# A change to a kernel

A Trainium2 kernel in raw Bass. Each change is traced through the code before it is run; then its result is given, and at the end why.

## The inputs

From the reference program:

~~~python
kernel_name = 'mk_sandwich_d1_jaxref_r8_2ba04a'
_drawn_inputs = setup_inputs
def setup_inputs(seed: int=0):
    np.random.seed(seed)
    _w = jnp.asarray
    def _L0_attn_setup():
        import jax, jax.numpy as jnp
        import numpy as np
        DIM = 512
        N_HEADS = 32
        N_KV_HEADS = 8
        HEAD_DIM = DIM // N_HEADS
        N_REP = N_HEADS // N_KV_HEADS
        THETA = 10000.0
        B, S = (4, 128)
        def _rope_cos_sin(seq_len):
            freqs = 1.0 / THETA ** (jnp.arange(0, HEAD_DIM, 2, dtype=jnp.float32) / HEAD_DIM)
            t = jnp.arange(seq_len, dtype=jnp.float32)
            ang = jnp.outer(t, freqs)
            return (jnp.cos(ang), jnp.sin(ang))
        def _apply_rope(x, cos, sin):
            xr = x[..., 0::2]
            xi = x[..., 1::2]
            c = cos[None, :, None, :]
            s = sin[None, :, None, :]
            out_r = xr * c - xi * s
            out_i = xr * s + xi * c
            return jnp.stack([out_r, out_i], axis=-1).reshape(x.shape)
        key = jax.random.key(seed)
        ks = jax.random.split(key, 5)
        sc = 1.0 / np.sqrt(DIM).astype(np.float32)
        x = jax.random.normal(ks[0], (B, S, DIM), jnp.float32)
        wq = jax.random.normal(ks[1], (DIM, N_HEADS * HEAD_DIM), jnp.float32) * sc
        wk = jax.random.normal(ks[2], (DIM, N_KV_HEADS * HEAD_DIM), jnp.float32) * sc
        wv = jax.random.normal(ks[3], (DIM, N_KV_HEADS * HEAD_DIM), jnp.float32) * sc
        wo = jax.random.normal(ks[4], (N_HEADS * HEAD_DIM, DIM), jnp.float32) * sc
        return {'x': x, 'wq': wq, 'wk': wk, 'wv': wv, 'wo': wo}
    _L0_attn_in = _L0_attn_setup()
    def _L0_ffn_setup():
        import jax, jax.numpy as jnp
        import numpy as np
        BATCH, TOK, DIM, OUT = (4, 256, 512, 512)
        E, R, TOP_K = (8, 16, 2)
        SCALING = 16.0 / R
        key = jax.random.key(seed)
        ks = jax.random.split(key, 6)
        return {'x': jax.random.normal(ks[0], (BATCH, TOK, DIM), dtype=jnp.float32), 'W_base': jax.random.normal(ks[1], (OUT, DIM), dtype=jnp.float32) / np.sqrt(DIM), 'b_base': jax.random.normal(ks[2], (OUT,), dtype=jnp.float32) * 0.01, 'W_gate': jax.random.normal(ks[3], (E, DIM), dtype=jnp.float32) * 0.01, 'A': jax.random.normal(ks[4], (E, R, DIM), dtype=jnp.float32) / np.sqrt(DIM), 'B': jax.random.normal(ks[5], (OUT, OUT // OUT * R * 0 + R), dtype=jnp.float32)[None].repeat(E, 0) * 0.0 + jax.random.normal(ks[5], (E, OUT, R), dtype=jnp.float32) * 0.02}
    _L0_ffn_in = _L0_ffn_setup()
    _d = {'L0_attn_x': _L0_attn_in['x'], 'L0_attn_wq': _L0_attn_in['wq'], 'L0_attn_wk': _L0_attn_in['wk'], 'L0_attn_wv': _L0_attn_in['wv'], 'L0_attn_wo': _L0_attn_in['wo'], 'L0_ffn_W_base': _L0_ffn_in['W_base'], 'L0_ffn_b_base': _L0_ffn_in['b_base'], 'L0_ffn_W_gate': _L0_ffn_in['W_gate'], 'L0_ffn_A': _L0_ffn_in['A'], 'L0_ffn_B': _L0_ffn_in['B']}
    _x0 = _d['L0_attn_x']
    _d['L0_attn_x'] = jax.random.normal(jax.random.fold_in(jax.random.key(seed), 1), (4, 256, 512), dtype=_x0.dtype)
    del _x0
    return _d
def setup_inputs(seed=0):
    import zlib
    import numpy as np
    out = dict(_drawn_inputs(seed))
    spreads = {}
    factors = {'L0_ffn_b_base': 8.0}
    for name, (base, spread) in spreads.items():
        noise = np.random.default_rng([zlib.crc32(name.encode()), seed]).standard_normal(out[name].shape)
        drawn = base * np.exp(spread * noise) if base else spread * noise
        out[name] = jnp.asarray(drawn.astype(out[name].dtype))
    for name, factor in factors.items():
        out[name] = (out[name] * factor).astype(out[name].dtype)
    return out
~~~

## The kernel

This version passes the check below. Parts that the changes do not touch are left out, as marked.

~~~python
import math
from contextlib import ExitStack
import numpy as np
import concourse.bass as bass
from concourse import mybir
F32 = mybir.dt.float32
F32R = mybir.dt.float32r
BF16 = mybir.dt.bfloat16
U32 = mybir.dt.uint32
ALU = mybir.AluOpType
ACT = mybir.ActivationFunctionType
AX = mybir.AxisListType
P = 128
BATCH, SEQ, DIM = 4, 256, 512
HEADS, KV_HEADS, HEAD_DIM = 32, 8, 16
REP = HEADS // KV_HEADS
FREQS = HEAD_DIM // 2
EXPERTS, RANK = 8, 16
EPS = 1e-5
TOKENS = BATCH * SEQ
TILES = TOKENS // P
KC = DIM // P
HALF = TOKENS // 2
GROUP_KV = 4
GROUP_HEADS = GROUP_KV * REP
GROUPS = BATCH * KV_HEADS // GROUP_KV
UNITS = BATCH * KV_HEADS
PARTS = 3
MAX_PARTS = 2
RUNS = ((0, 3), (3, 2), (5, 1))
TERMS = 6
SROWS = TERMS * HEAD_DIM
TROWS = SROWS + MAX_PARTS
RING = 5
PRING = 8
ST_LAG = 9
MAX_LAG = 6
PV_LAG = 14
STEPS = 4 * (GROUPS - 1) + PV_LAG + 3
MAX_STEP = {4 * gi + MAX_LAG - (gi == GROUPS - 1): gi for gi in range(GROUPS)}
LOADS = {7: 4, 15: 5, 18: 6, 22: 7}
VECTOR_OUT = 5
EARLY = {UNITS + ST_LAG - 1: 0, STEPS - 2: 1}
EARLY_OUT = {UNITS + 3: 0, UNITS + ST_LAG: 1}
VECTOR_ATTN = {UNITS: 0, UNITS + 4: 1}
SPREADS = {21: (0,), 25: (1,), UNITS + 1: (2, 3), 37: (4,), 41: (5,), 45: (6,), 49: (7,)}
POWER_TILE = 2
ROPE_3 = {0: 1, 1: 2}
MATMULS_4 = (1, 1, 1, 1, 1)
ROTATE_4, SPLIT_HIGH_4, SPLIT_MIDDLE_4, WRITE_4 = 5, 10, 12, 14
SPLIT_WEIGHTS = {15 + j: j for j in range(8)}
CAT = DIM + EXPERTS * RANK + EXPERTS
CATH = CAT // 2
YB = DIM - CATH
MASKED = -(2.0 ** 127)
def build(nc, x, wq, wk, wv, wo, wcat, lora_b, bias, tables, ident, maskq, iota, out):
    ctx = ExitStack()
    with ctx:
        place = {}
        def sb(name, shape, dt=F32):
            place[name] = nc.sbuf_base
            return ctx.enter_context(nc.sbuf_tensor(name, shape, dt))
        def over(name, shape, region, column):
            return nc.alloc_sbuf_tensor_at(name, shape, F32R, offset=place[region] + 4 * column)
        def sem(name):
            return ctx.enter_context(nc.semaphore(name))
# ... lines 67 to 71 left out
        tab_sb = region_c[:, 3072:4096].rearrange("p (a n) -> p a n", a=4)
        parts = region_c[:, 4096:7168].bitcast(BF16).rearrange("p (a i s n) -> p a i s n", a=2, i=2, s=PARTS)
# ... lines 74 to 89 left out
        kst = sb("kst", [P, RING, GROUP_KV, SEQ], BF16)
# ... lines 91 to 114 left out
        rope_t = region_a[:, 4096:8192].rearrange("p (a b n) -> p a b n", a=2, b=4)
        rot = region_a[:, 8192:10240].rearrange("p (a b n) -> p a b n", a=2, b=2)
        resid = region_a[:, 10240:12288].rearrange("p (a b n) -> p a b n", a=2, b=2)
        probs = region_a[:, :].rearrange("p (u a n) -> p u a n", u=PRING, a=3)
        region_b = sb("region_b", [P, RING * 2048])
        qst = region_b[:, :].bitcast(BF16).rearrange("p (s h n) -> p s h n", s=RING, h=GROUP_HEADS)
# ... lines 121 to 129 left out
        out_sb = region_b[:, 5632:6656].rearrange("p (a n) -> p a n", a=2)
        ps = ctx.enter_context(nc.psum_tensor("ps", [P, 8, 512], F32))
        q_scr = nc.dram_tensor("q_scr", [2, BATCH, PARTS * HEAD_DIM, GROUP_HEADS, SEQ], BF16, kind="Internal").ap()
        k_scr = nc.dram_tensor("k_scr", [2, SROWS, KV_HEADS, HALF], BF16, kind="Internal").ap()
        r_scr = nc.dram_tensor("r_scr", [GROUPS, 64, 64], F32, kind="Internal").ap()
        x_loaded = [sem(f"x_loaded{t}") for t in range(TILES)]
        ident_loaded = sem("ident_loaded")
# ... lines 137 to 151 left out
        proj_psum = sem("proj_psum")
        v_psum = sem("v_psum")
        v_ready = sem("v_ready")
        rope_mul = sem("rope_mul")
        rot_r = sem("rot_r")
        rot_i = sem("rot_i")
        part_h = sem("part_h")
        resid1 = [sem("resid1_r"), sem("resid1_i")]
        part_m = sem("part_m")
        part_l = [sem("part_l_r"), sem("part_l_i")]
        late_copied = sem("late_copied")
        late_multiplied = sem("late_multiplied")
        late_rotated = sem("late_rotated")
        late_left = sem("late_left")
        late_low = sem("late_low")
        scr_written = [sem(f"scr_written{i}") for i in range(5)]
        k_written = [sem(f"k_written{i}") for i in range(2)]
        qk_loaded = [sem(f"qk_loaded{i}") for i in range(RING)]
        s0_psum = sem("s0_psum")
        s12_psum = sem("s12_psum")
        s0_free = sem("s0_free")
# ... lines 173 to 215 left out
        SETS = [(0, 0), "K", (0, 1), (1, 0), (1, 1)]
        SET_BANKS = [(2, 3), (4, 5), (6, 7), (2, 3), (4, 5)]
        set_of = {s: i for i, s in enumerate(SETS)}
        WRITES_Q, WRITES_K = 16 * 2 * PARTS, 16 * 2 * len(RUNS)
        LOADS_QK = 16 * (len(RUNS) + 1)
        quarters = [(w[:, j, :], h[:, j, :], l[:, j, :]) for w, h, l in ((wo_sb, wo_h, wo_l), (wcat_sb, wcat_h, wcat_l))
                    for j in range(4)]
        def wait_o(engine, count):
            late = count - 2 * VECTOR_OUT
            engine.wait_ge(o_ready[late > 0], late if late > 0 else count)
        def copy_o(engine, copy, gi, qt):
            engine.wait_ge(o_psum, 2 * gi + qt + 1)
            if gi >= 2 and qt == 0:
                engine.wait_ge(den_loaded[(gi - 2) % 4], 16 * ((gi - 2) // 4 + 1))
                engine.wait_ge(num_loaded[(gi - 2) % 4], 64 * ((gi - 2) // 4 + 1))
            copy(o_sb[:, gi % 2, :, qt * P:(qt + 1) * P], ps[:, 6 + qt, :].rearrange("p (r n) -> p r n", r=REP))\
                .then_inc(o_ready[gi >= VECTOR_OUT], 1)
        def store_half(engine, half):
            t, cols = TILES - 1, slice(half * DIM // 2, (half + 1) * DIM // 2)
            engine.wait_ge(last_ready, half + 1)
            engine.dma_start(out[t * P:(t + 1) * P, cols], out_sb[:, t % 2, cols]).then_inc(last_stored[half], 16)
        block = ctx.enter_context(nc.Block())
        @block.sync
        def _(sp):
            sp.dma_start(x_sb[:, 0, :], x[0:P, :]).then_inc(x_loaded[0], 16)
# ... lines 241 to 256 left out
            def write_q(i):
                half, g = SETS[i]
                dst = q_scr[g, 2 * half:2 * half + 2].rearrange("b (s i f) h n -> s i (f h) b n", s=PARTS, i=2)
                for part in range(PARTS):
                    for ri in range(2):
                        if part == 0:
                            sp.wait_ge(part_h, 2 * i + 1 + ri)
                        elif part == 1:
                            sp.wait_ge(part_m, 2 * i + 1 + ri)
                        elif i == 4:
                            sp.wait_ge(late_low, ri + 1)
                        else:
                            sp.wait_ge(part_l[ri], i + 1)
                        sp.dma_start(dst[part, ri], parts[:, i % 2, ri, part, :].rearrange("p (b n) -> p b n", b=2))\
                            .then_inc(scr_written[i], 16)
            def write_k(part, half):
                i = set_of["K"]
                first, count = RUNS[part]
                dst = k_scr[half].rearrange("(s i f) h n -> i (f h) s n", s=TERMS, i=2)
                for ri in range(2):
                    if part == 0:
                        sp.wait_ge(part_h, 2 * i + 1 + ri)
                    elif part == 1:
                        sp.wait_ge(part_m, 2 * i + 1 + ri)
                    else:
                        sp.wait_ge(part_l[ri], i + 1)
                    rows = parts[half * 64:half * 64 + 64, i % 2, ri, part:part + 1, :]
                    sp.dma_start(dst[ri, :, first:first + count, :], rows.broadcast_to([64, count, HALF]))\
                        .then_inc(k_written[half], 16)
            def wait_ring(gi):
                if gi >= RING:
                    sp.wait_ge(t_psum, 2 * GROUP_KV * (gi - RING + 1))
                elif gi >= 2:
                    sp.wait_ge(xnt_psum, TILES)
            def load_q(gi):
                b, g = divmod(gi, 2)
                sp.wait_ge(scr_written[set_of[b // 2, g]], WRITES_Q)
                wait_ring(gi)
                for first, count in RUNS:
                    sp.dma_start(qst[first * HEAD_DIM:(first + count) * HEAD_DIM, gi % RING, :, :],
                                 q_scr[g, b, 0:count * HEAD_DIM, :, :]).then_inc(qk_loaded[gi % RING], 16)
            def load_k(gi):
                b, g = divmod(gi, 2)
                sp.wait_ge(k_written[b // 2], WRITES_K)
                wait_ring(gi)
                sp.dma_start(kst[0:SROWS, gi % RING, :, :],
                             k_scr[b // 2, :, g * GROUP_KV:(g + 1) * GROUP_KV, (b % 2) * SEQ:(b % 2 + 1) * SEQ])\
                    .then_inc(qk_loaded[gi % RING], 16)
            def stack_max(gi):
                sp.wait_ge(mrow_ready, gi + 1)
                for part in range(MAX_PARTS):
                    sp.dma_start(qst[SROWS + part:SROWS + part + 1, gi % RING, :, :],
                                 mrow[part * GROUP_HEADS:(part + 1) * GROUP_HEADS, gi % 2, :])\
                        .then_inc(mrow_stacked[gi % 2], 16)
# ... lines 311 to 321 left out
            def store_rden(gi):
                sp.wait_ge(rden_ready, gi + 1)
                sp.dma_start(r_scr[gi], rden_pk[64 * (gi % 2):64 * (gi % 2) + 64, :]).then_inc(rden_stored[gi % 2], 16)
            def spread_rden(gi):
# ... lines 326 to 330 left out
                sp.dma_start(rden_bc[64 * g:64 * g + 64, :],
                             src.unsqueeze(0).broadcast_to([HEAD_DIM, GROUP_KV, REP * SEQ])).then_inc(rden_loaded[gi % 4], 16)
            write_q(0)
            load_q(0)
            load_q(2)
            for part in range(PARTS):
                for half in range(2):
                    write_k(part, half)
            load_k(0)
            load_k(1)
            write_q(2)
            load_q(1)
            load_k(2)
            load_k(3)
            load_q(3)
# ... lines 346 to 369 left out
        def _(pool):
# ... lines 371 to 373 left out
            pool.wait_ge(pool_const, 2)
            pool.memset(v_aug[:, :, :, HEAD_DIM:HEAD_DIM + 1], 1.0).then_inc(pool_const, 1)
            pool.wait_ge(pool_const, 3)
            pool.memset(kst[SROWS:TROWS, :, :, :], 1.0).then_inc(pool_const, 1)
            pool.wait_ge(pool_const, 4)
            for i in range(len(SETS) - 1):
                a = i % 2
                pool.wait_ge(rope_mul, i + 1)
                if i >= 2:
                    pool.wait_ge(part_l[1], i - 1)
                    pool.wait_ge(part_h, 2 * (i - 2) + 2)
                pool.tensor_tensor(rot[:, a, 1, :], rope_t[:, a, 2, :], rope_t[:, a, 3, :], ALU.add).then_inc(rot_i, 1)
                pool.wait_ge(rot_i, i + 1)
                pool.wait_ge(part_h, 2 * i + 2)
                pool.tensor_tensor(resid[:, a, 1, :], rot[:, a, 1, :], parts[:, a, 1, 0, :], ALU.subtract)\
                    .then_inc(resid1[1], 1)
                pool.wait_ge(resid1[1], i + 1)
                pool.wait_ge(part_m, 2 * i + 2)
                pool.tensor_tensor(parts[:, a, 1, 2, :], resid[:, a, 1, :], parts[:, a, 1, 1, :], ALU.subtract)\
                    .then_inc(part_l[1], 1)
            def rotate_late():
                cos, sin = (tab_sb[:, j, :].unsqueeze(1).broadcast_to([P, 2, SEQ]) for j in range(2))
                re, im = (late_set[:, i, :].rearrange("p (b n) -> p b n", b=2) for i in range(2))
                pool.wait_ge(late_copied, 2)
                for j, (val, table) in enumerate(((re, cos), (im, sin), (re, sin), (im, cos))):
                    pool.tensor_tensor(late_mul[:, j, :].rearrange("p (b n) -> p b n", b=2), val, table, ALU.mult)\
                        .then_inc(late_multiplied, 1)
                for i, op in enumerate((ALU.subtract, ALU.add)):
                    pool.wait_ge(late_multiplied, 2 * i + 2)
                    pool.tensor_tensor(late_rot[:, i, :], late_mul[:, 2 * i, :], late_mul[:, 2 * i + 1, :], op)\
                        .then_inc(late_rotated, 1)
# ... lines 405 to 421 left out
            def attn_low_part(b):
                pool.wait_ge(attn_high, b + 1)
                pool.wait_ge(attn_low, b)
                pool.tensor_tensor(attn_l[:, b, :], attn_t[:, b, :], attn_h[:, b % 2, :].bitcast(F32), ALU.subtract)\
                    .then_inc(attn_low, 1)
# ... lines 427 to 478 left out
        def _(act):
            act.wait_ge(pool_const, 1)
            def bring_table(k, t):
                nc.scalar.activation(unused[:, k, t:t + 1], eps_sb[:, 0:1], (ACT.Exp, ACT.Sqrt)[k])
            bring_table(1, TILES)
            def sqrt(k, t):
                act.wait_ge(var_ready[k], t + 1)
                nc.scalar.activation(std[:, k, t:t + 1], mv[:, k, t, 1:2], ACT.Sqrt, bias=eps_sb[:, 0:1])\
                    .then_inc(std_ready[k], 1)
            def copy_xnt(t):
                act.wait_ge(xnt_psum, t + 1)
                nc.scalar.copy(xn_t[:, :, t * P:(t + 1) * P], ps[:, t % 2, :].rearrange("p (c n) -> p c n", c=KC))\
                    .then_inc(xnt_ready, 1)
            def split_high(i):
                a = i % 2
                for ri, ready in enumerate((rot_r, rot_i)):
                    if i == 4:
                        act.wait_ge(late_rotated, ri + 1)
                    else:
                        act.wait_ge(ready, i + 1)
                    if i >= 2:
                        if SETS[i - 2] == "K":
                            act.wait_ge(k_written[0], WRITES_K)
                            act.wait_ge(k_written[1], WRITES_K)
                        else:
                            act.wait_ge(scr_written[i - 2], WRITES_Q)
                    nc.scalar.copy(parts[:, a, ri, 0, :], (late_rot if i == 4 else rot[:, a])[:, ri, :])\
                        .then_inc(part_h, 1)
            def split_middle(i):
                a = i % 2
                for ri in range(2):
                    if i == 4:
                        act.wait_ge(late_left, ri + 1)
                    else:
                        act.wait_ge(resid1[ri], i + 1)
                    nc.scalar.copy(parts[:, a, ri, 1, :], late_resid[ri] if i == 4 else resid[:, a, ri, :])\
                        .then_inc(part_m, 1)
            def copy_v(g):
                act.wait_ge(v_psum, g + 1)
                act.wait_ge(pool_const, 3)
                for i in range(4):
                    last = nc.scalar.copy(v_aug[:, 4 * g + i, :, 0:HEAD_DIM],
                                          ps[:, 6 + g, i * P:(i + 1) * P].rearrange("p (h d) -> p h d", d=HEAD_DIM))
                last.then_inc(v_ready, 1)
# ... lines 523 to 535 left out
            copy_v(1)
            for i in range(1, 4):
                split_high(i)
                split_middle(i)
            def normalise(k, t, dst, src, ready):
                nc.scalar.activation(dst, src, ACT.Identity, scale=rstd[:, k, t:t + 1],
                                     bias=nmr[:, k, t:t + 1]).then_inc(ready, 1)
            def attn_high_part(b):
                act.wait_ge(attn_ready, b + 1)
# ... lines 545 to 589 left out
            for n in range(STEPS):
                u = n - ST_LAG
                if 0 <= u < UNITS:
                    act.wait_ge(t_psum, 2 * u + 1)
                    if u == 0:
                        act.wait_ge(proj_psum, len(SETS))
                        act.wait_ge(v_psum, 2)
                    if u == 2:
                        act.wait_ge(rot_r, 4)
                        act.wait_ge(rot_i, 4)
                    if u == 5:
                        act.wait_ge(part_l[0], 4)
                        act.wait_ge(part_l[1], 4)
                    if u >= PRING:
                        act.wait_ge(o_psum, 2 * ((u - PRING) // 4 + 1))
                    nc.scalar.activation(probs[:, u % PRING, 0, :], ps[:, 3, :], ACT.Exp,
                                         scale=float(HEAD_DIM) ** -0.5).then_inc(exp_done, 1)
                    act.wait_ge(t_psum, 2 * u + 2)
                    nc.scalar.activation(probs[:, u % PRING, 1:3, :], ps[:, 4:6, :], ACT.Exp,
# ... lines 609 to 619 left out
                if n in SPLIT_WEIGHTS:
                    j = SPLIT_WEIGHTS[n]
                    if j == 0:
                        act.wait_ge(late_loaded, 80)
                    if j == 4:
                        act.wait_ge(scr_written[3], WRITES_Q)
                        act.wait_ge(scr_written[4], WRITES_Q)
                    whole, high, low = quarters[j]
                    nc.scalar.copy(high, whole).then_inc(weight_high, 1)
                if n == ROTATE_4:
                    act.wait_ge(proj_psum, len(SETS))
                    for i in range(2):
                        nc.scalar.copy(late_set[:, i, :], ps[:, SET_BANKS[4][i], :]).then_inc(late_copied, 1)
                if n == SPLIT_HIGH_4:
                    split_high(4)
# ... lines 635 to 644 left out
        def _(dve):
            chained = [0]
            def link(*instructions):
                for ins in instructions:
                    ins.then_inc(dve_chain, 1)
                chained[0] += len(instructions)
                dve.wait_ge(dve_chain, chained[0])
            def ln_stats(k, t, src):
                link(nc.vector.bn_stats(stats[:, k, t, :], src))
                nc.vector.bn_aggr(mv[:, k, t, :], stats[:, k, t, :]).then_inc(var_ready[k], 1)
# ... lines 655 to 662 left out
            def ln_apply(k, t, dst, src):
                return nc.vector.tensor_scalar(dst, src, mv[:, k, t, 0:1], rstd[:, k, t:t + 1],
                                               ALU.subtract, ALU.mult)
            def input_norm(t):
                ln_scale(0, t)
                ln_apply(0, t, xn_sb[:, t, :], x_sb[:, t, :]).then_inc(xn_ready, 1)
# ... lines 669 to 677 left out
            nc.vector.tensor_copy(mask_bf[:, :, :], mask_f[:, :].unsqueeze(1).broadcast_to([P, REP, P]))\
                .then_inc(bf_const, 1)
            dve.wait_ge(tab_loaded, 16)
            def rope(i, step):
                a = i % 2
                if step == 0:
                    tab = 2 if SETS[i] == "K" else 0
                    cos, sin = (tab_sb[:, tab + j, :].unsqueeze(1).broadcast_to([P, 2, SEQ]) for j in range(2))
                    re, im = (ps[:, bank, :].rearrange("p (b n) -> p b n", b=2) for bank in SET_BANKS[i])
                    dve.wait_ge(proj_psum, i + 1)
                    if i >= 2:
                        dve.wait_ge(rot_r, i - 1)
                        dve.wait_ge(rot_i, i - 1)
                    for j, (val, table) in enumerate(((re, cos), (im, sin), (re, sin), (im, cos))):
                        last = nc.vector.tensor_tensor(rope_t[:, a, j, :].rearrange("p (b n) -> p b n", b=2), val,
                                                       table, ALU.mult)
                    last.then_inc(rope_mul, 1)
                elif step == 1:
                    dve.wait_ge(rope_mul, i + 1)
                    if i >= 2:
                        dve.wait_ge(part_l[0], i - 1)
                    nc.vector.tensor_tensor(rot[:, a, 0, :], rope_t[:, a, 0, :], rope_t[:, a, 1, :], ALU.subtract)\
                        .then_inc(rot_r, 1)
                    dve.wait_ge(part_h, 2 * i + 1)
                    nc.vector.tensor_tensor(resid[:, a, 0, :], rot[:, a, 0, :], parts[:, a, 0, 0, :], ALU.subtract)\
                        .then_inc(resid1[0], 1)
                else:
                    dve.wait_ge(resid1[0], i + 1)
                    dve.wait_ge(part_m, 2 * i + 1)
                    nc.vector.tensor_tensor(parts[:, a, 0, 2, :], resid[:, a, 0, :], parts[:, a, 0, 1, :],
                                            ALU.subtract).then_inc(part_l[0], 1)
            for i in range(3):
                for step in range(3):
                    rope(i, step)
            rope(3, 0)
            def invert(gi):
                rows = slice(64 * (gi % 2), 64 * (gi % 2) + 64)
                dve.wait_ge(den_loaded[gi % 4], 16 * (gi // 4 + 1))
                if gi >= 2:
                    dve.wait_ge(rden_stored[gi % 2], 16 * (gi // 2))
                nc.vector.reciprocal(rden_pk[rows, :], den_pk[rows, :]).then_inc(rden_ready, 1)
            def divide_and_split(b):
                for g in range(2):
# ... lines 721 to 816 left out
            for n in range(STEPS):
# ... lines 818 to 827 left out
                if k == 0 and 1 <= gi <= GROUPS:
# ... lines 829 to 832 left out
                        dve.wait_ge(mt_psum, gi - 1)
                    link(nc.vector.tensor_copy(high, full))
                    nc.vector.tensor_tensor(low, full, high, ALU.subtract).then_inc(nmax_split, 1)
                if n in ROPE_3:
                    rope(3, ROPE_3[n])
                gi, r = divmod(n - PV_LAG, 4)
                if r in (0, 2) and VECTOR_OUT <= gi < GROUPS:
                    copy_o(dve, nc.vector.tensor_copy, gi, r // 2)
# ... lines 841 to 853 left out
        def _(pe):
# ... lines 855 to 863 left out
            def project(i, first=0, count=2 * KC):
                if i >= 3:
                    pe.wait_ge(rope_mul, i - 2)
                if SETS[i] == "K":
                    pe.wait_ge(wk_loaded, 16)
                    pe.wait_ge(xnt_ready, TILES)
                    for ri in range(2):
                        for c in range(KC):
                            for half in range(2):
                                last = nc.tensor.matmul(ps[64 * half:64 * half + 64, SET_BANKS[i][ri], :],
                                                        wk_sb[:, c, 64 * ri:64 * ri + 64],
                                                        xn_t[:, c, half * HALF:(half + 1) * HALF],
                                                        start=(c == 0), stop=(c == KC - 1))
                else:
                    half, g = SETS[i]
                    pe.wait_ge(wq_loaded[g], 16)
                    if i == 2:
                        pe.wait_ge(v_ready, 2)
                    pe.wait_ge(xnt_ready, 4 * half + 4)
                    for m in range(first, first + count):
                        ri, c = divmod(m, KC)
                        col = (2 * g + ri) * P
                        last = nc.tensor.matmul(ps[:, SET_BANKS[i][ri], :], wq_sb[:, c, col:col + P],
                                                xn_t[:, c, half * HALF:(half + 1) * HALF],
                                                start=(c == 0), stop=(c == KC - 1))
                if first + count == 2 * KC:
                    last.then_inc(proj_psum, 1)
            def project_v(t):
                pe.wait_ge(wv_loaded, 16)
                pe.wait_ge(xnt_ready, t + 1)
                for c in range(KC):
                    last = nc.tensor.matmul(ps[:, 6 + t // 4, (t % 4) * P:(t % 4 + 1) * P],
                                            xn_t[:, c, t * P:(t + 1) * P], wv_sb[:, c, :],
                                            start=(c == 0), stop=(c == KC - 1))
                if t % 4 == 3:
                    last.then_inc(v_psum, 1)
            def turn_and_project_v(first):
                for t in range(first, first + 4):
                    turn_x(t)
                    if t > first:
                        project_v(t - 1)
                project_v(first + 3)
            turn_and_project_v(0)
            project(0)
            turn_and_project_v(4)
            for i in range(1, 4):
                project(i)
            project(4, 0, 2 * KC - sum(MATMULS_4))
            def scores(n):
                gi, k = divmod(n, GROUP_KV)
                slot = gi % RING
                if k == 0:
                    pe.wait_ge(qk_loaded[slot], LOADS_QK * (gi // RING + 1))
                if n == 0:
                    pe.wait_ge(bf_const, 2)
                    pe.wait_ge(v_ready, 2)
                    pe.wait_ge(rope_mul, 4)
                    pe.wait_ge(pool_const, 4)
                else:
                    pe.wait_ge(s0_free, n)
                gj, r = divmod(n - MAX_LAG - 1, 4)
                if r == 0 and 0 <= gj < GROUPS:
                    pe.wait_ge(mrow_ready, gj + 1)
                nc.tensor.matmul(ps[:, 0, :], ident_bf[:, :], mask_bf[:, :, :].rearrange("p r k -> p (r k)"),
                                 start=True, stop=False, skip_group_check=True)
                for r in range(REP):
                    h = k * REP + r
                    last = nc.tensor.matmul(ps[:, 0, r * P:(r + 1) * P], qst[0:SROWS, slot, h, 0:P],
                                            kst[0:SROWS, slot, k, 0:P], start=False, stop=(r == REP - 1),
                                            skip_group_check=True)
                last.then_inc(s0_psum, 1)
            def scores_more(n):
                gi, k = divmod(n, GROUP_KV)
                slot = gi % RING
                if n >= 1:
                    pe.wait_ge(s12_free, n)
                nc.tensor.matmul(ps[:, 2, :], ident_bf[:, :], mask_bf[:, :, :].rearrange("p r k -> p (r k)"),
                                 start=True, stop=False, skip_group_check=True)
                for r in range(REP):
                    h = k * REP + r
# ... lines 944 to 955 left out
            def scores_t(u):
# ... lines 957 to 959 left out
                    pe.wait_ge(mrow_stacked[gi % 2], 16 * MAX_PARTS * (gi // 2 + 1))
                if u == 0:
                    pe.wait_ge(late_copied, 2)
                for j, (kt, qt) in enumerate(((0, 0), (0, 1), (1, 1))):
                    if u >= 1 and j < 2:
                        pe.wait_ge(exp_done, 2 * u - 1 + j)
                    last = nc.tensor.matmul(ps[:, 3 + j, :], kst[0:TROWS, slot, k, kt * P:(kt + 1) * P],
# ... lines 967 to 1091 left out
def kernel(L0_attn_x, L0_attn_wq, L0_attn_wk, L0_attn_wv, L0_attn_wo, L0_ffn_W_base, L0_ffn_b_base, L0_ffn_W_gate,
# ... lines 1093 to 1095 left out
    def arr(a):
        return np.asarray(a)
# ... lines 1098 to 1104 left out
    arrays = {
# ... lines 1106 to 1108 left out
        "iota": np.tile(np.arange(EXPERTS, dtype=np.float32), (P, 1)),
# ... lines 1110 to 1112 left out
    args = [nc.dram_tensor(n, a.shape, mybir.dt.from_np(a.dtype), kind="ExternalInput").ap() for n, a in arrays.items()]
    out = nc.dram_tensor("out", [TOKENS, DIM], F32, kind="ExternalOutput").ap()
# ... lines 1115 to 1118 left out
~~~

## The check

Each version is built for the chip and then run in the instruction-level simulator with its race detector on. The run must end, and the outputs must be finite and agree with the reference within bounds. A version can fail by a data race, a semaphore race, a deadlock, NaN or inf, wrong values, a read of memory that it has not written, or a refusal by the build. The simulator fills memory that was never written with NaN and refuses most reads of bytes that still belong to an earlier tile.

## Change 1, to the kernel above

~~~diff
--- before.py
+++ after.py
@@ -45,8 +45,7 @@
 VECTOR_ATTN = {UNITS: 0, UNITS + 4: 1}
 SPREADS = {21: (0,), 25: (1,), UNITS + 1: (2, 3), 37: (4,), 41: (5,), 45: (6,), 49: (7,)}
 POWER_TILE = 2
-ROPE_3 = {0: 1, 1: 2}
-MATMULS_4 = (1, 1, 1, 1, 1)
+MATMULS_4 = (2, 2, 2, 1, 1)
 ROTATE_4, SPLIT_HIGH_4, SPLIT_MIDDLE_4, WRITE_4 = 5, 10, 12, 14
 SPLIT_WEIGHTS = {15 + j: j for j in range(8)}
 CAT = DIM + EXPERTS * RANK + EXPERTS
@@ -130,7 +129,7 @@
         out_sb = region_b[:, 5632:6656].rearrange("p (a n) -> p a n", a=2)
         ps = ctx.enter_context(nc.psum_tensor("ps", [P, 8, 512], F32))
         q_scr = nc.dram_tensor("q_scr", [2, BATCH, PARTS * HEAD_DIM, GROUP_HEADS, SEQ], BF16, kind="Internal").ap()
-        k_scr = nc.dram_tensor("k_scr", [2, SROWS, KV_HEADS, HALF], BF16, kind="Internal").ap()
+        k_scr = nc.dram_tensor("k_scr", [BATCH, PARTS, HEAD_DIM, KV_HEADS, SEQ], BF16, kind="Internal").ap()
         r_scr = nc.dram_tensor("r_scr", [GROUPS, 64, 64], F32, kind="Internal").ap()
         x_loaded = [sem(f"x_loaded{t}") for t in range(TILES)]
         ident_loaded = sem("ident_loaded")
@@ -152,13 +151,13 @@
         proj_psum = sem("proj_psum")
         v_psum = sem("v_psum")
         v_ready = sem("v_ready")
+        real_mul = sem("real_mul")
         rope_mul = sem("rope_mul")
-        rot_r = sem("rot_r")
-        rot_i = sem("rot_i")
+        rotated = [[sem(f"rotated{i}_{h}") for h in "ri"] for i in range(4)]
         part_h = sem("part_h")
-        resid1 = [sem("resid1_r"), sem("resid1_i")]
+        left = [[sem(f"left{i}_{h}") for h in "ri"] for i in range(4)]
         part_m = sem("part_m")
-        part_l = [sem("part_l_r"), sem("part_l_i")]
+        part_l = [[sem(f"part_l{i}_{h}") for h in "ri"] for i in range(4)]
         late_copied = sem("late_copied")
         late_multiplied = sem("late_multiplied")
         late_rotated = sem("late_rotated")
@@ -166,6 +165,7 @@
         late_low = sem("late_low")
         scr_written = [sem(f"scr_written{i}") for i in range(5)]
         k_written = [sem(f"k_written{i}") for i in range(2)]
+        second_half = sem("second_half")
         qk_loaded = [sem(f"qk_loaded{i}") for i in range(RING)]
         s0_psum = sem("s0_psum")
         s12_psum = sem("s12_psum")
@@ -216,8 +216,8 @@
         SETS = [(0, 0), "K", (0, 1), (1, 0), (1, 1)]
         SET_BANKS = [(2, 3), (4, 5), (6, 7), (2, 3), (4, 5)]
         set_of = {s: i for i, s in enumerate(SETS)}
-        WRITES_Q, WRITES_K = 16 * 2 * PARTS, 16 * 2 * len(RUNS)
-        LOADS_QK = 16 * (len(RUNS) + 1)
+        WRITES = 16 * 2 * PARTS
+        LOADS_QK = 16 * 2 * len(RUNS)
         quarters = [(w[:, j, :], h[:, j, :], l[:, j, :]) for w, h, l in ((wo_sb, wo_h, wo_l), (wcat_sb, wcat_h, wcat_l))
                     for j in range(4)]
         def wait_o(engine, count):
@@ -234,6 +234,18 @@
             t, cols = TILES - 1, slice(half * DIM // 2, (half + 1) * DIM // 2)
             engine.wait_ge(last_ready, half + 1)
             engine.dma_start(out[t * P:(t + 1) * P, cols], out_sb[:, t % 2, cols]).then_inc(last_stored[half], 16)
+        def write_k(engine, part, half):
+            i = set_of["K"]
+            dst = k_scr[2 * half:2 * half + 2, part].rearrange("b (i f) h n -> i (f h) b n", i=2)
+            for ri in range(2):
+                if part == 0:
+                    engine.wait_ge(part_h, 2 * i + 1 + ri)
+                elif part == 1:
+                    engine.wait_ge(part_m, 2 * i + 1 + ri)
+                else:
+                    engine.wait_ge(part_l[i][ri], 1)
+                rows = parts[64 * half:64 * half + 64, i % 2, ri, part, :].rearrange("p (b n) -> p b n", b=2)
+                engine.dma_start(dst[ri], rows).then_inc(k_written[half], 16)
         block = ctx.enter_context(nc.Block())
         @block.sync
         def _(sp):
@@ -266,42 +278,30 @@
                         elif i == 4:
                             sp.wait_ge(late_low, ri + 1)
                         else:
-                            sp.wait_ge(part_l[ri], i + 1)
+                            sp.wait_ge(part_l[i][ri], 1)
                         sp.dma_start(dst[part, ri], parts[:, i % 2, ri, part, :].rearrange("p (b n) -> p b n", b=2))\
                             .then_inc(scr_written[i], 16)
-            def write_k(part, half):
-                i = set_of["K"]
-                first, count = RUNS[part]
-                dst = k_scr[half].rearrange("(s i f) h n -> i (f h) s n", s=TERMS, i=2)
-                for ri in range(2):
-                    if part == 0:
-                        sp.wait_ge(part_h, 2 * i + 1 + ri)
-                    elif part == 1:
-                        sp.wait_ge(part_m, 2 * i + 1 + ri)
-                    else:
-                        sp.wait_ge(part_l[ri], i + 1)
-                    rows = parts[half * 64:half * 64 + 64, i % 2, ri, part:part + 1, :]
-                    sp.dma_start(dst[ri, :, first:first + count, :], rows.broadcast_to([64, count, HALF]))\
-                        .then_inc(k_written[half], 16)
             def wait_ring(gi):
                 if gi >= RING:
                     sp.wait_ge(t_psum, 2 * GROUP_KV * (gi - RING + 1))
                 elif gi >= 2:
                     sp.wait_ge(xnt_psum, TILES)
-            def load_q(gi):
+            def load_q(gi, heads=slice(0, GROUP_HEADS), loaded=None):
                 b, g = divmod(gi, 2)
-                sp.wait_ge(scr_written[set_of[b // 2, g]], WRITES_Q)
+                sp.wait_ge(scr_written[set_of[b // 2, g]], WRITES)
                 wait_ring(gi)
                 for first, count in RUNS:
-                    sp.dma_start(qst[first * HEAD_DIM:(first + count) * HEAD_DIM, gi % RING, :, :],
-                                 q_scr[g, b, 0:count * HEAD_DIM, :, :]).then_inc(qk_loaded[gi % RING], 16)
+                    sp.dma_start(qst[first * HEAD_DIM:(first + count) * HEAD_DIM, gi % RING, heads, :],
+                                 q_scr[g, b, 0:count * HEAD_DIM, heads, :]).then_inc(loaded or qk_loaded[gi % RING], 16)
             def load_k(gi):
                 b, g = divmod(gi, 2)
-                sp.wait_ge(k_written[b // 2], WRITES_K)
+                sp.wait_ge(k_written[b // 2], WRITES)
                 wait_ring(gi)
-                sp.dma_start(kst[0:SROWS, gi % RING, :, :],
-                             k_scr[b // 2, :, g * GROUP_KV:(g + 1) * GROUP_KV, (b % 2) * SEQ:(b % 2 + 1) * SEQ])\
-                    .then_inc(qk_loaded[gi % RING], 16)
+                for part, (first, count) in enumerate(RUNS):
+                    rows = k_scr[b, part, :, g * GROUP_KV:(g + 1) * GROUP_KV, :].rearrange("r h n -> r (h n)")
+                    sp.dma_start(kst[first * HEAD_DIM:(first + count) * HEAD_DIM, gi % RING, :, :],
+                                 rows.unsqueeze(0).broadcast_to([count, HEAD_DIM, GROUP_KV * SEQ]))\
+                        .then_inc(qk_loaded[gi % RING], 16)
             def stack_max(gi):
                 sp.wait_ge(mrow_ready, gi + 1)
                 for part in range(MAX_PARTS):
@@ -334,12 +334,12 @@
             load_q(0)
             load_q(2)
             for part in range(PARTS):
-                for half in range(2):
-                    write_k(part, half)
+                write_k(sp, part, 0)
             load_k(0)
             load_k(1)
             write_q(2)
-            load_q(1)
+            load_q(1, slice(0, GROUP_HEADS // 2))
+            load_q(1, slice(GROUP_HEADS // 2, GROUP_HEADS), second_half)
             load_k(2)
             load_k(3)
             load_q(3)
@@ -376,21 +376,28 @@
             pool.wait_ge(pool_const, 3)
             pool.memset(kst[SROWS:TROWS, :, :, :], 1.0).then_inc(pool_const, 1)
             pool.wait_ge(pool_const, 4)
-            for i in range(len(SETS) - 1):
+            for i in (0, 2, 3):
                 a = i % 2
+                halves = (1,) if i < 3 else (0, 1)
                 pool.wait_ge(rope_mul, i + 1)
                 if i >= 2:
-                    pool.wait_ge(part_l[1], i - 1)
+                    pool.wait_ge(part_l[i - 2][1], 1)
                     pool.wait_ge(part_h, 2 * (i - 2) + 2)
-                pool.tensor_tensor(rot[:, a, 1, :], rope_t[:, a, 2, :], rope_t[:, a, 3, :], ALU.add).then_inc(rot_i, 1)
-                pool.wait_ge(rot_i, i + 1)
-                pool.wait_ge(part_h, 2 * i + 2)
-                pool.tensor_tensor(resid[:, a, 1, :], rot[:, a, 1, :], parts[:, a, 1, 0, :], ALU.subtract)\
-                    .then_inc(resid1[1], 1)
-                pool.wait_ge(resid1[1], i + 1)
-                pool.wait_ge(part_m, 2 * i + 2)
-                pool.tensor_tensor(parts[:, a, 1, 2, :], resid[:, a, 1, :], parts[:, a, 1, 1, :], ALU.subtract)\
-                    .then_inc(part_l[1], 1)
+                if i == 3:
+                    pool.wait_ge(part_l[i - 2][0], 1)
+                    pool.tensor_tensor(rot[:, a, 0, :], rope_t[:, a, 0, :], rope_t[:, a, 1, :], ALU.subtract)\
+                        .then_inc(rotated[i][0], 1)
+                pool.tensor_tensor(rot[:, a, 1, :], rope_t[:, a, 2, :], rope_t[:, a, 3, :], ALU.add).then_inc(rotated[i][1], 1)
+                for ri in halves:
+                    pool.wait_ge(rotated[i][ri], 1)
+                    pool.wait_ge(part_h, 2 * i + 1 + ri)
+                    pool.tensor_tensor(resid[:, a, ri, :], rot[:, a, ri, :], parts[:, a, ri, 0, :], ALU.subtract)\
+                        .then_inc(left[i][ri], 1)
+                for ri in halves:
+                    pool.wait_ge(left[i][ri], 1)
+                    pool.wait_ge(part_m, 2 * i + 1 + ri)
+                    pool.tensor_tensor(parts[:, a, ri, 2, :], resid[:, a, ri, :], parts[:, a, ri, 1, :], ALU.subtract)\
+                        .then_inc(part_l[i][ri], 1)
             def rotate_late():
                 cos, sin = (tab_sb[:, j, :].unsqueeze(1).broadcast_to([P, 2, SEQ]) for j in range(2))
                 re, im = (late_set[:, i, :].rearrange("p (b n) -> p b n", b=2) for i in range(2))
@@ -491,17 +498,17 @@
                     .then_inc(xnt_ready, 1)
             def split_high(i):
                 a = i % 2
-                for ri, ready in enumerate((rot_r, rot_i)):
+                for ri in range(2):
                     if i == 4:
                         act.wait_ge(late_rotated, ri + 1)
                     else:
-                        act.wait_ge(ready, i + 1)
+                        act.wait_ge(rotated[i][ri], 1)
                     if i >= 2:
                         if SETS[i - 2] == "K":
-                            act.wait_ge(k_written[0], WRITES_K)
-                            act.wait_ge(k_written[1], WRITES_K)
+                            act.wait_ge(k_written[0], WRITES)
+                            act.wait_ge(k_written[1], WRITES)
                         else:
-                            act.wait_ge(scr_written[i - 2], WRITES_Q)
+                            act.wait_ge(scr_written[i - 2], WRITES)
                     nc.scalar.copy(parts[:, a, ri, 0, :], (late_rot if i == 4 else rot[:, a])[:, ri, :])\
                         .then_inc(part_h, 1)
             def split_middle(i):
@@ -510,7 +517,7 @@
                     if i == 4:
                         act.wait_ge(late_left, ri + 1)
                     else:
-                        act.wait_ge(resid1[ri], i + 1)
+                        act.wait_ge(left[i][ri], 1)
                     nc.scalar.copy(parts[:, a, ri, 1, :], late_resid[ri] if i == 4 else resid[:, a, ri, :])\
                         .then_inc(part_m, 1)
             def copy_v(g):
@@ -536,7 +543,12 @@
             copy_v(1)
             for i in range(1, 4):
                 split_high(i)
+                if SETS[i] == "K":
+                    write_k(act, 0, 1)
                 split_middle(i)
+                if SETS[i] == "K":
+                    write_k(act, 1, 1)
+                    write_k(act, 2, 1)
             def normalise(k, t, dst, src, ready):
                 nc.scalar.activation(dst, src, ACT.Identity, scale=rstd[:, k, t:t + 1],
                                      bias=nmr[:, k, t:t + 1]).then_inc(ready, 1)
@@ -592,14 +604,16 @@
                 if 0 <= u < UNITS:
                     act.wait_ge(t_psum, 2 * u + 1)
                     if u == 0:
-                        act.wait_ge(proj_psum, len(SETS))
+                        act.wait_ge(proj_psum, 2 * len(SETS))
                         act.wait_ge(v_psum, 2)
                     if u == 2:
-                        act.wait_ge(rot_r, 4)
-                        act.wait_ge(rot_i, 4)
+                        for ri in range(2):
+                            act.wait_ge(rotated[2][ri], 1)
+                            act.wait_ge(rotated[3][ri], 1)
                     if u == 5:
-                        act.wait_ge(part_l[0], 4)
-                        act.wait_ge(part_l[1], 4)
+                        for ri in range(2):
+                            act.wait_ge(part_l[2][ri], 1)
+                            act.wait_ge(part_l[3][ri], 1)
                     if u >= PRING:
                         act.wait_ge(o_psum, 2 * ((u - PRING) // 4 + 1))
                     nc.scalar.activation(probs[:, u % PRING, 0, :], ps[:, 3, :], ACT.Exp,
@@ -622,12 +636,12 @@
                     if j == 0:
                         act.wait_ge(late_loaded, 80)
                     if j == 4:
-                        act.wait_ge(scr_written[3], WRITES_Q)
-                        act.wait_ge(scr_written[4], WRITES_Q)
+                        act.wait_ge(scr_written[3], WRITES)
+                        act.wait_ge(scr_written[4], WRITES)
                     whole, high, low = quarters[j]
                     nc.scalar.copy(high, whole).then_inc(weight_high, 1)
                 if n == ROTATE_4:
-                    act.wait_ge(proj_psum, len(SETS))
+                    act.wait_ge(proj_psum, 2 * len(SETS))
                     for i in range(2):
                         nc.scalar.copy(late_set[:, i, :], ps[:, SET_BANKS[4][i], :]).then_inc(late_copied, 1)
                 if n == SPLIT_HIGH_4:
@@ -678,38 +692,51 @@
             nc.vector.tensor_copy(mask_bf[:, :, :], mask_f[:, :].unsqueeze(1).broadcast_to([P, REP, P]))\
                 .then_inc(bf_const, 1)
             dve.wait_ge(tab_loaded, 16)
-            def rope(i, step):
+            def rope_real(i):
+                if i >= 2:
+                    dve.wait_ge(rotated[i - 2][0], 1)
+                    dve.wait_ge(rotated[i - 2][1], 1)
+                rope_products(i, 0).then_inc(real_mul, 1)
+            def rope_products(i, ri):
+                a, tab = i % 2, 2 if SETS[i] == "K" else 0
+                cos, sin = (tab_sb[:, tab + j, :].unsqueeze(1).broadcast_to([P, 2, SEQ]) for j in range(2))
+                val = ps[:, SET_BANKS[i][ri], :].rearrange("p (b n) -> p b n", b=2)
+                dve.wait_ge(proj_psum, 2 * i + ri + 1)
+                for j, table in ((0, cos), (2, sin)) if ri == 0 else ((1, sin), (3, cos)):
+                    last = nc.vector.tensor_tensor(rope_t[:, a, j, :].rearrange("p (b n) -> p b n", b=2), val, table,
+                                                   ALU.mult)
+                return last
+            def rope_sum(i, ri):
                 a = i % 2
-                if step == 0:
-                    tab = 2 if SETS[i] == "K" else 0
-                    cos, sin = (tab_sb[:, tab + j, :].unsqueeze(1).broadcast_to([P, 2, SEQ]) for j in range(2))
-                    re, im = (ps[:, bank, :].rearrange("p (b n) -> p b n", b=2) for bank in SET_BANKS[i])
-                    dve.wait_ge(proj_psum, i + 1)
-                    if i >= 2:
-                        dve.wait_ge(rot_r, i - 1)
-                        dve.wait_ge(rot_i, i - 1)
-                    for j, (val, table) in enumerate(((re, cos), (im, sin), (re, sin), (im, cos))):
-                        last = nc.vector.tensor_tensor(rope_t[:, a, j, :].rearrange("p (b n) -> p b n", b=2), val,
-                                                       table, ALU.mult)
-                    last.then_inc(rope_mul, 1)
-                elif step == 1:
+                if i >= 2:
+                    dve.wait_ge(part_l[i - 2][ri], 1)
+                nc.vector.tensor_tensor(rot[:, a, ri, :], rope_t[:, a, 2 * ri, :], rope_t[:, a, 2 * ri + 1, :],
+                                        ALU.add if ri else ALU.subtract).then_inc(rotated[i][ri], 1)
+            def rope_left(i, ri):
+                a = i % 2
+                dve.wait_ge(rotated[i][ri], 1)
+                dve.wait_ge(part_h, 2 * i + 1 + ri)
+                nc.vector.tensor_tensor(resid[:, a, ri, :], rot[:, a, ri, :], parts[:, a, ri, 0, :], ALU.subtract)\
+                    .then_inc(left[i][ri], 1)
+            def rope_low(i, ri):
+                a = i % 2
+                dve.wait_ge(left[i][ri], 1)
+                dve.wait_ge(part_m, 2 * i + 1 + ri)
+                nc.vector.tensor_tensor(parts[:, a, ri, 2, :], resid[:, a, ri, :], parts[:, a, ri, 1, :],
+                                        ALU.subtract).then_inc(part_l[i][ri], 1)
+            for i in range(3):
+                rope_real(i)
+                rope_products(i, 1).then_inc(rope_mul, 1)
+                for ri in (0, 1) if SETS[i] == "K" else (0,):
                     dve.wait_ge(rope_mul, i + 1)
-                    if i >= 2:
-                        dve.wait_ge(part_l[0], i - 1)
-                    nc.vector.tensor_tensor(rot[:, a, 0, :], rope_t[:, a, 0, :], rope_t[:, a, 1, :], ALU.subtract)\
-                        .then_inc(rot_r, 1)
-                    dve.wait_ge(part_h, 2 * i + 1)
-                    nc.vector.tensor_tensor(resid[:, a, 0, :], rot[:, a, 0, :], parts[:, a, 0, 0, :], ALU.subtract)\
-                        .then_inc(resid1[0], 1)
-                else:
-                    dve.wait_ge(resid1[0], i + 1)
-                    dve.wait_ge(part_m, 2 * i + 1)
-                    nc.vector.tensor_tensor(parts[:, a, 0, 2, :], resid[:, a, 0, :], parts[:, a, 0, 1, :],
-                                            ALU.subtract).then_inc(part_l[0], 1)
-            for i in range(3):
-                for step in range(3):
-                    rope(i, step)
-            rope(3, 0)
+                    rope_sum(i, ri)
+                for ri in (0, 1) if SETS[i] == "K" else (0,):
+                    rope_left(i, ri)
+                if i == 2:
+                    rope_real(3)
+                for ri in (0, 1) if SETS[i] == "K" else (0,):
+                    rope_low(i, ri)
+            rope_products(3, 1).then_inc(rope_mul, 1)
             def invert(gi):
                 rows = slice(64 * (gi % 2), 64 * (gi % 2) + 64)
                 dve.wait_ge(den_loaded[gi % 4], 16 * (gi // 4 + 1))
@@ -833,8 +860,6 @@
                         dve.wait_ge(mt_psum, gi - 1)
                     link(nc.vector.tensor_copy(high, full))
                     nc.vector.tensor_tensor(low, full, high, ALU.subtract).then_inc(nmax_split, 1)
-                if n in ROPE_3:
-                    rope(3, ROPE_3[n])
                 gi, r = divmod(n - PV_LAG, 4)
                 if r in (0, 2) and VECTOR_OUT <= gi < GROUPS:
                     copy_o(dve, nc.vector.tensor_copy, gi, r // 2)
@@ -874,6 +899,7 @@
                                                         wk_sb[:, c, 64 * ri:64 * ri + 64],
                                                         xn_t[:, c, half * HALF:(half + 1) * HALF],
                                                         start=(c == 0), stop=(c == KC - 1))
+                        last.then_inc(proj_psum, 1)
                 else:
                     half, g = SETS[i]
                     pe.wait_ge(wq_loaded[g], 16)
@@ -886,8 +912,8 @@
                         last = nc.tensor.matmul(ps[:, SET_BANKS[i][ri], :], wq_sb[:, c, col:col + P],
                                                 xn_t[:, c, half * HALF:(half + 1) * HALF],
                                                 start=(c == 0), stop=(c == KC - 1))
-                if first + count == 2 * KC:
-                    last.then_inc(proj_psum, 1)
+                        if c == KC - 1:
+                            last.then_inc(proj_psum, 1)
             def project_v(t):
                 pe.wait_ge(wv_loaded, 16)
                 pe.wait_ge(xnt_ready, t + 1)
@@ -908,16 +934,17 @@
             turn_and_project_v(4)
             for i in range(1, 4):
                 project(i)
-            project(4, 0, 2 * KC - sum(MATMULS_4))
             def scores(n):
                 gi, k = divmod(n, GROUP_KV)
                 slot = gi % RING
                 if k == 0:
                     pe.wait_ge(qk_loaded[slot], LOADS_QK * (gi // RING + 1))
+                if n == GROUP_KV + GROUP_KV // 2:
+                    pe.wait_ge(second_half, 16 * len(RUNS))
                 if n == 0:
                     pe.wait_ge(bf_const, 2)
                     pe.wait_ge(v_ready, 2)
-                    pe.wait_ge(rope_mul, 4)
+                    pe.wait_ge(rope_mul, 3)
                     pe.wait_ge(pool_const, 4)
                 else:
                     pe.wait_ge(s0_free, n)
@@ -937,6 +964,8 @@
                 slot = gi % RING
                 if n >= 1:
                     pe.wait_ge(s12_free, n)
+                else:
+                    pe.wait_ge(real_mul, 4)
                 nc.tensor.matmul(ps[:, 2, :], ident_bf[:, :], mask_bf[:, :, :].rearrange("p r k -> p (r k)"),
                                  start=True, stop=False, skip_group_check=True)
                 for r in range(REP):
@@ -960,6 +989,7 @@
                     pe.wait_ge(mrow_stacked[gi % 2], 16 * MAX_PARTS * (gi // 2 + 1))
                 if u == 0:
                     pe.wait_ge(late_copied, 2)
+                    pe.wait_ge(rope_mul, 4)
                 for j, (kt, qt) in enumerate(((0, 0), (0, 1), (1, 1))):
                     if u >= 1 and j < 2:
                         pe.wait_ge(exp_done, 2 * u - 1 + j)
~~~

### Trace

1. The diff, hunk by hunk.
- `ROPE_3` goes; `MATMULS_4` becomes (2,2,2,1,1).
- `k_scr` is reshaped to [4,3,16,8,256].
- Semaphores: `real_mul`, `second_half`, and per-set lists `rotated`, `left`, `part_l` replace `rot_r`, `rot_i`, `resid1`, `part_l`.
- `WRITES` replaces `WRITES_Q`/`WRITES_K`; `LOADS_QK` is rebuilt.
- `write_k` becomes shared; half 1 moves to the ScalarE queue.
- `load_q` gains a head slice and semaphore; `load_k` broadcasts on the read side; `load_q(1)` is split.
- GpSimd runs sets 0, 2, 3, both halves of set 3.
- ScalarE waits are renamed; its `proj_psum` counts double.
- VectorE's `rope` is split in pieces; the in-loop set-3 calls go.
- PE increments `proj_psum` per bank; the early `project(4, ...)` goes; waits in `scores`, `scores_more`, `scores_t` change.

2. Projection counts. For K, `last.then_inc(proj_psum, 1)` stands in the `ri` loop, so it fires twice. For Q, `if c == KC - 1` fires at m=3 and m=7. Sets 0 to 4 end at 2, 4, 6, 8, 10. `rope_products` waits for 2i+ri+1: set 0 waits for 1, 2; set 2 for 5, 6; set 3 for 7, 8. ScalarE waits for 10 before copying banks 4 and 5. The five `MATMULS_4` entries sum to 8 = `2 * KC`, the amount no longer issued early; cumulative ends 2, 4, 6, 7, 8. The loop that issues them is left out. On the printed numbers they end by step 4, and `ROTATE_4` is 5.

3. Do score matmuls overwrite banks still being read? Project 3 rewrites banks 2, 3 after `rope_mul` 1, and project 4 rewrites 4, 5 after `rope_mul` 2. `scores(0)` now needs only 3, which frees banks 6, 7; it writes bank 0. `scores_more(0)` writes bank 2, holding set 3's real half; `pe.wait_ge(real_mul, 4)` follows both VectorE reads of it. Bank 3 is first rewritten by `scores_t(0)`, after `rope_mul` 4; banks 4, 5 after `late_copied` 2. The banks are covered one by one, as the Trainium skill's PSUM page demands per bank and quadrant.

4. VectorE by hand. i=0: real products to `rope_t` 0, 2, then 1, 3, `rope_mul` 1; sum, left, low for ri 0. i=1 (K): both halves on VectorE, with self-waits on `rope_mul`, `rotated[1]`, `left[1]`. i=2: `rotated[0][0]` and `rotated[0][1]` show that slot 0 of `rope_t` was read, the latter from GpSimd; the sum waits for `part_l[0][0]`. Before the low part, `rope_real(3)` waits for `rotated[1]`, both halves, then overwrites slot 1 products 0 and 2. Products 1 and 3 follow in program order behind the same waits. Same-engine reads of fresh data have a semaphore, which the skill's VectorE page says DRAIN does not replace.

5. GpSimd at i=3. It waits for `rope_mul` 4, `part_l[1][1]`, `part_h` 4 and `part_l[1][0]`. Those cover set 1's readers of `rot[:,1]` and `resid[:,1]`: each low part waited for `part_m`, hence for ScalarE's read of `resid`, and each `left` waited for `part_h`. Then `rotated[3]`, `left[3]`, `part_l[3]` each rise once per half. Operands are SBUF `tensor_tensor`, and no PSUM is named. At i=2 `part_h` 2 and `part_l[0][1]` play the same role.

6. Could that order cycle? ScalarE `split_high(2)` needs `rotated[2][0]` (VectorE), `rotated[2][1]` (GpSimd) and `scr_written[0]` at 96, which SP writes first. VectorE's `rope_left(2,0)` needs `part_h` 5, then `rope_real(3)` needs `proj_psum` 7 from project 3, already queued behind `rope_mul` 1. `split_middle(2)` needs GpSimd's `left[2][1]`, which needs `part_h` 6. Then `split_high(3)` needs `rope_mul` 4 through GpSimd plus both `k_written` at 96. SP supplies half 0; ScalarE issued half 1 earlier itself, behind `part_l[1]`, and VectorE's `rope_low(1, ri)` needs only `part_m` 3, 4, already incremented. The chain runs out without returning to itself.

7. Reuse of `parts`. Set 3's high copy waits for both `k_written` at 96: three parts, two halves ri, 16 each. Low writes wait for `part_m`, issued after that high copy. Set 4 waits for `scr_written[2]`, whose last stores waited for `part_l[2]`, hence for all readers of the old parts.

8. K layout. Write: `k_scr[2*half:2*half+2, part]` rearranged to i, (f h), b, n; `dst[ri]` is [64,2,256], and rows are 64 partitions of 512 split (2,256). Head stride 256 and f stride 2048 merge. Feature row is 8i+f. Load: [16,1024] broadcast to [3,16,1024], [2,...], [1,...] fills kst rows 0–47, 48–79, 80–95. Term order is high, high, high, middle, middle, low, the earlier `RUNS` mapping. The destination is [48,4,256] in the same element order; `spread_rden` likewise pairs a [64, ...] destination with a [16,4,1024] source in code that builds. Batches 0, 1 use `k_written[0]`, and 2, 3 use `k_written[1]`.

9. Load counts. `LOADS_QK` = 96: three q and three k DMAs. For group 1, q heads 0–7 go to `qk_loaded[1]`, heads 8–15 to `second_half` (48). `scores(4)`, `scores(5)` read heads 0–7; n = 4+2 = 6 waits for 48 before heads 8–15. Later `scores_t` work on that group is behind it on PE. Group 6 reloads slot 1 only after `t_psum` 16 and expects 192 = 2×96. No second load of a slot is in flight beside the first.

10. `probs` over old buffers. Slot 2 is columns 3072–4607 and reaches `rope_t` at 4096; u=2 waits for `rotated[2]` and `rotated[3]`, both halves. Slot 5 reaches `rot` at 8192 and slots 6, 7 reach `resid`; u=5 waits for all of `part_l[2]`, `part_l[3]`. `xn_t` is covered at u=0 by `proj_psum` 10 and `v_psum` 2, which imply every projection has finished.

11. Semaphores grow by 20 (26 new, 6 removed); the total cannot be formed because declarations are left out. The hardware has 256. Left-out waits on `proj_psum` or uses of removed names cannot be checked.

12. Forecast: no printed line opens a race, a miscount or a cycle. The riskiest access is `scores_more(0)` writing bank 2 while set 3's real half may be unread; `pe.wait_ge(real_mul, 4)` closes it. The residual risk lies in left-out waits whose counts changed meaning. A pass is expected.

Verdict before the run: it passes the check (chance of passing: 80 in 100).

### Result

The version passed the check. It also gave the right result on a Trainium2 chip.

## Why change 1 passed

A near version failed with a semaphore race:

~~~text
SemaphoreRace: DVE (I-1163) increments semaphore 146:part_l_i from 1 to 2 and is not ordered after SP (I-91)'s wait for it >= 1, which can be met by Pool (I-373) (incremented it to 1) and also by this update: on hardware the wait may pass after either.
~~~

From that version to this one (the hunks that bear on the fault; 5 others are left out):

~~~diff
--- before.py
+++ after.py
@@ -154,10 +154,9 @@
         real_mul = sem("real_mul")
         rope_mul = sem("rope_mul")
-        rot_r = sem("rot_r")
-        rot_i = sem("rot_i")
+        rotated = [[sem(f"rotated{i}_{h}") for h in "ri"] for i in range(4)]
         part_h = sem("part_h")
-        resid1 = [sem("resid1_r"), sem("resid1_i")]
+        left = [[sem(f"left{i}_{h}") for h in "ri"] for i in range(4)]
         part_m = sem("part_m")
-        part_l = [sem("part_l_r"), sem("part_l_i")]
+        part_l = [[sem(f"part_l{i}_{h}") for h in "ri"] for i in range(4)]
         late_copied = sem("late_copied")
         late_multiplied = sem("late_multiplied")
@@ -280,5 +279,5 @@
                             sp.wait_ge(late_low, ri + 1)
                         else:
-                            sp.wait_ge(part_l[ri], i + 1)
+                            sp.wait_ge(part_l[i][ri], 1)
                         sp.dma_start(dst[part, ri], parts[:, i % 2, ri, part, :].rearrange("p (b n) -> p b n", b=2))\
                             .then_inc(scr_written[i], 16)
@@ -383,21 +382,21 @@
                 pool.wait_ge(rope_mul, i + 1)
                 if i >= 2:
-                    pool.wait_ge(part_l[1], i - 1)
+                    pool.wait_ge(part_l[i - 2][1], 1)
                     pool.wait_ge(part_h, 2 * (i - 2) + 2)
                 if i == 3:
-                    pool.wait_ge(part_l[0], i - 1)
+                    pool.wait_ge(part_l[i - 2][0], 1)
                     pool.tensor_tensor(rot[:, a, 0, :], rope_t[:, a, 0, :], rope_t[:, a, 1, :], ALU.subtract)\
-                        .then_inc(rot_r, 1)
-                pool.tensor_tensor(rot[:, a, 1, :], rope_t[:, a, 2, :], rope_t[:, a, 3, :], ALU.add).then_inc(rot_i, 1)
+                        .then_inc(rotated[i][0], 1)
+                pool.tensor_tensor(rot[:, a, 1, :], rope_t[:, a, 2, :], rope_t[:, a, 3, :], ALU.add).then_inc(rotated[i][1], 1)
                 for ri in halves:
-                    pool.wait_ge((rot_r, rot_i)[ri], i + 1)
+                    pool.wait_ge(rotated[i][ri], 1)
                     pool.wait_ge(part_h, 2 * i + 1 + ri)
                     pool.tensor_tensor(resid[:, a, ri, :], rot[:, a, ri, :], parts[:, a, ri, 0, :], ALU.subtract)\
-                        .then_inc(resid1[ri], 1)
+                        .then_inc(left[i][ri], 1)
                 for ri in halves:
-                    pool.wait_ge(resid1[ri], i + 1)
+                    pool.wait_ge(left[i][ri], 1)
                     pool.wait_ge(part_m, 2 * i + 1 + ri)
                     pool.tensor_tensor(parts[:, a, ri, 2, :], resid[:, a, ri, :], parts[:, a, ri, 1, :], ALU.subtract)\
-                        .then_inc(part_l[ri], 1)
+                        .then_inc(part_l[i][ri], 1)
             def rotate_late():
                 cos, sin = (tab_sb[:, j, :].unsqueeze(1).broadcast_to([P, 2, SEQ]) for j in range(2))
@@ -709,19 +710,19 @@
                 a = i % 2
                 if i >= 2:
-                    dve.wait_ge(part_l[ri], i - 1)
+                    dve.wait_ge(part_l[i - 2][ri], 1)
                 nc.vector.tensor_tensor(rot[:, a, ri, :], rope_t[:, a, 2 * ri, :], rope_t[:, a, 2 * ri + 1, :],
-                                        ALU.add if ri else ALU.subtract).then_inc((rot_r, rot_i)[ri], 1)
+                                        ALU.add if ri else ALU.subtract).then_inc(rotated[i][ri], 1)
             def rope_left(i, ri):
                 a = i % 2
-                dve.wait_ge((rot_r, rot_i)[ri], i + 1)
+                dve.wait_ge(rotated[i][ri], 1)
                 dve.wait_ge(part_h, 2 * i + 1 + ri)
                 nc.vector.tensor_tensor(resid[:, a, ri, :], rot[:, a, ri, :], parts[:, a, ri, 0, :], ALU.subtract)\
-                    .then_inc(resid1[ri], 1)
+                    .then_inc(left[i][ri], 1)
             def rope_low(i, ri):
                 a = i % 2
-                dve.wait_ge(resid1[ri], i + 1)
+                dve.wait_ge(left[i][ri], 1)
                 dve.wait_ge(part_m, 2 * i + 1 + ri)
                 nc.vector.tensor_tensor(parts[:, a, ri, 2, :], resid[:, a, ri, :], parts[:, a, ri, 1, :],
-                                        ALU.subtract).then_inc(part_l[ri], 1)
+                                        ALU.subtract).then_inc(part_l[i][ri], 1)
             for i in range(3):
                 rope_real(i)
~~~

The easiest place to break was the new division of labour. Set 0's imaginary low part is made by GpSimd (`for i in (0, 2, 3)`), while K's is now made by VectorE. In the near version both ended in the one counter `part_l[ri]`.

The message names that counter: SP waits for `part_l_i` >= 1, Pool I-373 raised it to 1, and DVE I-1163 raises it to 2 without being ordered after the wait. The SP wait is likely `write_q(0)`'s last one, at i + 1 = 1.

VectorE's `rope_low(1, 1)` waits for `left` and `part_m` 4. ScalarE reaches 4 without waiting for GpSimd's low part of set 0, so either increment could come first. SP could then store `parts[:, 0, 1, 2, :]` before it was written.

Here `part_l = [[sem(f"part_l{i}_{h}") for h in "ri"] for i in range(4)]` gives each set and half its own semaphore, incremented once, and `sp.wait_ge(part_l[i][ri], 1)` has one possible source. `rotated` and `left` follow the same scheme.

The rule comes from the message: no other, unordered increment may be able to meet a wait. The old kernel was protected because GpSimd alone incremented `part_l[1]` and VectorE alone `part_l[0]`.

The trace in hindsight. The forecast was right. Steps 4 to 6 carried it, but they close the risk only in part. Step 5 notes that set 3's semaphores "each rise once per half"; no step asks which engines may increment a shared counter, the question on which the near version failed.

One phrase of step 2 is wrong: 8 is the whole of `project(4)`, and only 3 of those matmuls (`2 * KC` minus the old sum 5) had been issued early; its counts hold.

Recounted and right: WRITES 96, LOADS_QK 96, 48 for `second_half`, 192 for group 6, 26 new and 6 removed semaphores, and slot 2 of `probs` at columns 3072 to 4607.

Step 2 rested on the left-out loop that uses `MATMULS_4`, step 9 on the place of `scores_t`, step 10 on where `xn_t` lies, and step 8 on `spread_rden`. The result settles the build's acceptance of the broadcast loads and of the semaphore total.

To carry over. When a change moves some iterations of a producer to another engine, check each counter they shared: if one engine's increment is ordered neither after a wait nor after the increments that the wait counts, that wait can be met by the wrong one, whereas one semaphore per iteration and half, raised once, leaves a single source.
